# A change to a kernel

A Trainium2 kernel in raw Bass. Each change is traced through the code before it is run; then its result is given, and at the end why.

## The inputs

From the reference program:

~~~python
kernel_name = 'mk_adaln_ffn_d1_seqx_r2_bef02c'
_drawn_inputs = setup_inputs
def setup_inputs(seed: int=0):
    np.random.seed(seed)
    _w = jnp.asarray
    def _rec_inputs():
        import jax
        import jax.numpy as jnp
        _rk = jax.random.key(seed)
        x = -0.000125 + 0.9999 * jax.random.normal(jax.random.fold_in(_rk, 1), (8, 512, 2048), jnp.float32)
        _lenS = 512 - jax.random.randint(jax.random.fold_in(_rk, 7), (8,), 0, max(1, 512 // 4) + 1, jnp.int32)
        _lenS2 = 512 - jax.random.randint(jax.random.fold_in(_rk, 8), (8,), 0, max(1, 512 // 4) + 1, jnp.int32)
        itok_B_3_7 = jax.random.randint(jax.random.fold_in(_rk, 11), (8,), 3, 8, jnp.int32)
        return (x, itok_B_3_7)
    x, itok_B_3_7 = _rec_inputs()
    def _L0_cond_setup():
        import jax, jax.numpy as jnp
        import numpy as np
        RANK = 16
        ALPHA = 16.0
        SCALING = ALPHA / RANK
        N_ADAPTERS = 8
        IN_F = 2048
        OUT_F = 2048
        BATCH = 4
        SEQ = 1024
        key = jax.random.key(seed)
        kx, ka, kb, ki = jax.random.split(key, 4)
        x = jax.random.normal(kx, (BATCH, SEQ, IN_F), dtype=jnp.float32)
        A = jax.random.normal(ka, (N_ADAPTERS, OUT_F, RANK), dtype=jnp.float32) * 0.02
        B = jax.random.normal(kb, (N_ADAPTERS, RANK, IN_F), dtype=jnp.float32) * 0.02
        adapter_ids = jax.random.randint(ki, (BATCH,), 0, N_ADAPTERS, dtype=jnp.int32)
        return {'x': x, 'A': A, 'B': B, 'adapter_ids': adapter_ids}
    _L0_cond_all = _L0_cond_setup()
    _L0_cond_in = {k: v for k, v in _L0_cond_all.items() if k in ('A', 'B')}
    del _L0_cond_all
    def _L0_ffn_setup():
        import jax, jax.numpy as jnp
        import numpy as np
        TOP_K = 2
        SCALING = 32.0 / 64.0
        key = jax.random.key(seed)
        ks = jax.random.split(key, 6)
        Bsz, S, Din, Dout, R, E = (4, 1024, 2048, 2048, 64, 16)
        x = jax.random.normal(ks[0], (Bsz, S, Din), dtype=jnp.float32)
        base_w = jax.random.normal(ks[1], (Dout, Din), dtype=jnp.float32) * 0.02
        base_b = jax.random.normal(ks[2], (Dout,), dtype=jnp.float32) * 0.02
        A = jax.random.normal(ks[3], (R, Din), dtype=jnp.float32) * (1.0 / np.sqrt(Din))
        B = jax.random.normal(ks[4], (E, Dout, R), dtype=jnp.float32) * 0.02
        router_w = jax.random.normal(ks[5], (E, Din), dtype=jnp.float32) * 0.02
        return {'x': x, 'base_w': base_w, 'base_b': base_b, 'A': A, 'B': B, 'router_w': router_w}
    _L0_ffn_all = _L0_ffn_setup()
    _L0_ffn_in = {k: v for k, v in _L0_ffn_all.items() if k in ('base_w', 'base_b', 'A', 'B', 'router_w')}
    del _L0_ffn_all
    return {'x': x, 'itok_B_3_7': itok_B_3_7, 'L0_cond_A': _L0_cond_in['A'], 'L0_cond_B': _L0_cond_in['B'], 'L0_ffn_base_w': _L0_ffn_in['base_w'], 'L0_ffn_base_b': _L0_ffn_in['base_b'], 'L0_ffn_A': _L0_ffn_in['A'], 'L0_ffn_B': _L0_ffn_in['B'], 'L0_ffn_router_w': _L0_ffn_in['router_w']}
def setup_inputs(seed=0):
    import zlib
    import numpy as np
    out = dict(_drawn_inputs(seed))
    spreads = {}
    factors = {'L0_ffn_base_b': 2.768, 'L0_ffn_A': 8.0, 'L0_ffn_B': 8.0, 'L0_ffn_router_w': 8.0}
    for name, (base, spread) in spreads.items():
        noise = np.random.default_rng([zlib.crc32(name.encode()), seed]).standard_normal(out[name].shape)
        drawn = base * np.exp(spread * noise) if base else spread * noise
        out[name] = jnp.asarray(drawn.astype(out[name].dtype))
    for name, factor in factors.items():
        out[name] = (out[name] * factor).astype(out[name].dtype)
    return out
~~~

## The kernel

This version passes the check below. Parts that the changes do not touch are left out, as marked.

~~~python
from contextlib import ExitStack
import concourse.bass as bass
from concourse import mybir
F32 = mybir.dt.float32
F32R = mybir.dt.float32r
I32 = mybir.dt.int32
U32 = mybir.dt.uint32
ALU = mybir.AluOpType
ACT = mybir.ActivationFunctionType
AX = mybir.AxisListType
P = 128
BANK = 512
RING = 4
XRING = 8
def adaln_ffn(nc, x, itok, cond_A, cond_B, base_w, base_b, ffn_A, ffn_B, router_w, out):
    NB, T, D = x.shape
    NAD, _, RK = cond_A.shape
    E, O, R = ffn_B.shape
    NT = T // P
    NC = D // BANK
    KD = D // P
    KC = KD // NC
    OC = O // BANK
    EH = E // 2
    NP = E // 2
    MT = OC * NT
    assert T == BANK and NB * RK == P and NAD * RK == P and 2 * R == P and EH * RK == P and D == O
    W_GROUPS = O // (NT * P)
    NW = W_GROUPS * KD
    TB_R, TB = 2 * RK, 3 * RK
    SQ = 32
    RS = (R + E + SQ - 1) // SQ
    NQ = P // SQ
    XD = D // NQ // 2
    BK = 2 * RK
    ET = BANK // P
    EG = 4
    GROUPS = E // EG * OC
    PER_C = E // EG
    KH = KD // 2
    PIECES = 2 * W_GROUPS
    WB = 4
    x_v = x.rearrange("b (t p) d -> b p t d", p=P)
    out_v = out.rearrange("b (t p) d -> b p t d", p=P)
    w_q = base_w.rearrange("(g t l) (q d) -> g q l t d", t=BANK // SQ, l=SQ, q=NQ)
    bexp_v = ffn_B.rearrange("(i a q) (c p t) r -> c q i p a (t r)", q=2, a=EG, c=OC, t=ET)
    condb_v = cond_B.rearrange("n k d -> (n k) d").rearrange("(t l) (q d) -> q l t d", l=SQ, q=NQ)
    ffna_v = ffn_A.rearrange("(t l) (q d) -> q l t d", l=SQ, q=NQ)
    x_0 = x[0].rearrange("(t l) (q d) -> q l t d", l=SQ, q=NQ)
    x_q = x.rearrange("b (t l) (q g d) -> b g q l t d", l=SQ, q=NQ, g=2)
    condA_q = cond_A.rearrange("n (q a l r) k -> n q l a (r k)", q=NQ, l=SQ, r=2)
    with ExitStack() as ctx:
        def sb(name, shape, dt=F32):
            return ctx.enter_context(nc.sbuf_tensor(name, shape, dt))
        def sem(name):
            return ctx.enter_context(nc.semaphore(name))
        def f32(ap):
            return ap.bitcast(F32)
        g_dram = nc.dram_tensor("g_hilo", (2, P, O), F32, kind="Internal").ap()
        xbuf = [sb(f"xbuf{q}", [P, NT, D]) for q in range(2)]
        xres = xbuf[1]
        xquad = xbuf[0][:, :, :].rearrange("p t d -> p (t d)").rearrange("p (g t d) -> p g t d", g=2, d=XD)
        bexpT = sb("bexpT", [P, OC, NP, BANK])
        with (nc.sbuf_tensor("early", [P, 2, KD // RING, BANK], F32) as early,
              nc.sbuf_tensor("early_u", [P, 2, 2, EG, ET * R], F32) as early_u):
            wT = early[:, 0, :, :]
            e_early = [early_u[:, q, l, :, :] for q, l in ((1, 0), (1, 1), (0, 1))]
            a_t = early[:, 1, :, :].rearrange("p l o -> p (l o)").rearrange("p (s m) -> p s m", s=KD)
        h_r = sb("h_r", [P, 2, 2, 2, BANK], F32R)
        u_r = sb("u_r", [P, 2, 2, 2, T], F32R)
        sbx_r = sb("sbx_r", [P, 2, T], F32R)
        gm_r = sb("gm_r", [P, O], F32R)
        xT = sb("xT", [P, XRING, T])
# ... lines 74 to 97 left out
        def carve(at, n):
            return flat[:, at:at + n]
        conda_q = carve(0, D).rearrange("p (n a f) -> p n a f", n=NAD, f=2 * RK)
        condb_q = carve(D, D).rearrange("p (t d) -> p t d", t=P // SQ)
        ffna_q = carve(2 * D, RS * BANK).rearrange("p (t d) -> p t d", t=RS)
        ffnaT = carve(3 * D, KD * RS * SQ).rearrange("p (s m) -> p s m", s=KD)
        xquad0 = carve(4 * D, 4 * D).rearrange("p (t d) -> p t d", d=BANK)
        e_in = e_early + [xT[:, XRING // 2:XRING // 2 + 2, :].rearrange("p a t -> p (a t)")
                          .rearrange("p (a m) -> p a m", a=EG)]
        w_in = [xbuf[b][:, :, :].rearrange("p t d -> p (t d)").rearrange("p (h t d) -> p h t d", h=2, d=XD)[:, h]
                for b, h in ((1, 0), (1, 1), (0, 0), (0, 1))]
        bias_n = xT[:, XRING // 2:, :].rearrange("p a t -> p (a t)")
        bT_all = xT[:, 0:XRING // 2, :].rearrange("p a t -> p (a t)").rearrange("p (j n k) -> p j n k", n=NAD, k=RK)
        grT = tmp[0:E, :, :].rearrange("e a t -> e (a t)").rearrange("e (b g k) -> e b g k", b=NB, k=RK)
        g_out = [f32(u_r[:, 0, 0, :, :])] * (W_GROUPS - 1) + [tmp[:, :, :]]
        ps = ctx.enter_context(nc.psum_tensor("ps", [P, 8, BANK], F32))
        HB, ACC, MISC, BXB = 2, 4, 6, 7
        s_const, s_idn, s_masks, s_iota = sem("const"), sem("idn"), sem("masks"), sem("iota")
        s_tok, s_conda, s_condb, s_small, s_bias = sem("tok"), sem("conda"), sem("condb"), sem("small"), sem("bias")
        s_load = [sem(f"w_loaded{k}") for k in range(WB)]
        s_ein = [sem(f"expert_in{k}") for k in range(4)]
        s_ef, s_ec = sem("experts_flipped"), sem("experts_copied")
        s_store = [sem(f"store{c}") for c in range(OC)]
        s_xres = [sem(f"xres{c}") for c in range(NC)]
        s_x0 = sem("x0_loaded")
        s_xquad = [sem(f"xquad{g}") for g in range(2)]
        s_gst, s_gm = sem("g_stored"), [sem(f"gm{c}") for c in range(NC)]
        s_biashi, s_biaslo = sem("bias_hi"), sem("bias_lo")
        s_a = sem("a_copied")
        s_wt, s_wmm = sem("w_transposed"), sem("w_used")
        s_ghi, s_glo = sem("g_hi"), sem("g_lo")
        s_fat, s_bT, s_bsel = sem("ffna_transposed"), sem("b_transposed"), sem("b_selected")
        s_sm, s_grs, s_sel, s_table = sem("ga_gr"), sem("gr_copied"), sem("gr_spread"), sem("table_done")
        s_cur = sem("cur")
        s_xe, s_bxq = sem("x_transposed"), sem("bx_products")
# ... lines 133 to 140 left out
        DVE_PER_FRONT = 17
        def need(eng, s, v):
            if v > 0:
                eng.wait_ge(s, v)
        class Batch:
            def __init__(self, n):
                self.n, self.half, self.q = n, n // 2, n % 2
        def batches(step):
            for n in range(NB):
                step(Batch(n), Batch(n + 1) if n + 1 < NB else None)
        def is_last(f):
            return f.n + 1 >= NB
        X_AT = {38 + i: (2 * i, 2 * i + 1) for i in range(8)}
        BX_AFTER = {42: 4, 46: 8}
        SLOT_AT = {47: 8, 49: 9, 52: 10, 54: 11, 56: 12, 59: 13, 61: 14}
        SLOT_LAG = 2
        GA_AFTER, SEL_AFTER = 21, 24
        AT_AT, BT_AT, FA_AT, GA_AT, SEL_AT = 3, 12, 20, 23, 27
        H_AFTER = 61
        E_AT = {18: 0, 21: 1, 24: 2, 27: 3, 31: 4, 35: 5, 39: 6, 43: 7, 48: 8, 52: 9, 55: 10, 59: 11}
        E_LATE = {0: 12, 1: 13, 3: 14, 5: 15}
        E_SLOT = (0, 1, 2, 0, 1, 2, 0, 1, 2, 0, 1, 3, 0, 1, 0, 1)
        E_FIRST, E_FRESH, EIN_AT = 3, 11, 48
        GHI_AT, GLO_AT = 17, 19
        PIECE_AT = {4: 4, 12: 5, 20: 6, 28: 7}
        X0_AT, XRES_AT, XQ_AT = 4, 52, 60
        EB = 0
        def e_where(g):
            return g // PER_C, g // 2 % 2, g % 2
        def e_users(g):
            return [k for k in range(g) if E_SLOT[k] == E_SLOT[g]]
        def e_next(g):
            return [k for k in range(g + 1, GROUPS) if E_SLOT[k] == E_SLOT[g]][:1]
        def load_experts(eng, g):
            c, q, i = e_where(g)
            if e_users(g):
                eng.wait_ge(s_ef, e_users(g)[-1] + 1)
            elif g == E_FRESH:
                eng.wait_ge(s_bxq, KD)
            eng.dma_start(e_in[E_SLOT[g]], bexp_v[c, q, i]).then_inc(s_ein[E_SLOT[g]], 16)
        def load_small(eng, qs):
            for q in qs:
                eng.dma_start(ffna_q[q * SQ:(q + 1) * SQ, 0:R // SQ, :], ffna_v[q]).then_inc(s_small, 16)
                eng.dma_start(ffna_q[q * SQ:q * SQ + E, R // SQ, :], router_w[:, q * BANK:(q + 1) * BANK])\
                   .then_inc(s_small, 16)
        def load_cond_b(eng, qs):
            for q in qs:
                eng.dma_start(condb_q[q * SQ:(q + 1) * SQ], condb_v[q]).then_inc(s_condb, 16)
        T_AT = {m: (2 * m, 2 * m + 1) for m in range(8)}
        BX_BEFORE = {4: range(0, 8), 8: range(8, 16)}
        REFILL_AT = {4: 0, 8: 1}
        H_LO_AT = 1
        BXP_AT = 8
        SPREAD_AT, MAX_AT, EXP_AT, TOP_AT, COMB_AT, COMBK_AT = 9, 9, 9, 10, 11, 12
        CT_AT = UP_AT = {13: 0, 14: 1}
        def load_xquad(eng, b, g, qs):
            for q in qs:
                eng.dma_start(xquad[q * SQ:(q + 1) * SQ, g], x_q[b, g, q]).then_inc(s_xquad[g], 16)
        def load_x0(eng, qs):
            for q in qs:
                eng.dma_start(xquad0[q * SQ:(q + 1) * SQ], x_0[q]).then_inc(s_x0, 16)
        def load_w(eng, n, qs):
            need(eng, s_wt, (n - WB + 1) * KH)
            for q in qs:
                eng.dma_start(w_in[n % WB][q * SQ:(q + 1) * SQ], w_q[n // 2, q, :, :, n % 2 * XD:(n % 2 + 1) * XD])\
                   .then_inc(s_load[n % WB], 16)
        def load_xres(eng, b, c):
            eng.dma_start(xres[:, :, c * BANK:(c + 1) * BANK],
                          x_v[b, :, :, c * BANK:(c + 1) * BANK]).then_inc(s_xres[c], 16)
        def xquad_free(eng, f, g):
            eng.wait_ge(s_xe, f.n * KD + (g + 1) * KD // 2)
        def load_cond_a(eng, ns):
            for n in ns:
                for q in range(NQ):
                    eng.dma_start(conda_q[q * SQ:(q + 1) * SQ, n, :, :], condA_q[n, q]).then_inc(s_conda, 16)
        def adapter(eng, b):
            return eng.value_load(tok[0:1, b:b + 1], min_val=0, max_val=NAD - 1)
        block = ctx.enter_context(nc.Block())
        @block.sync
        def _(sp):
            def store_g(g):
                sp.wait_ge(s_glo, g + 1)
                sp.dma_start(g_dram[:, :, g * BANK:(g + 1) * BANK].rearrange("l p o -> p l o"),
                             g_out[g]).then_inc(s_gst, 16)
            def load_gm(b, c):
                for rep in range(2):
                    for l in range(2):
                        row = (2 * rep + l) * RK
                        sp.dma_start(f32(gm_r[row:row + RK, c * BANK:(c + 1) * BANK]),
                                     g_dram[l, b * RK:(b + 1) * RK, c * BANK:(c + 1) * BANK]).then_inc(s_gm[c], 16)
            load_w(sp, 0, (0, 1))
            for row in (64, 96):
                sp.dma_start(bias_n[row:row + 1, :], base_b.rearrange("(a o) -> a o", a=1)).then_inc(s_bias, 16)
            load_cond_a(sp, range(0, NAD // 2))
            load_w(sp, 1, (0, 1))
            load_cond_b(sp, (0, 1))
            load_experts(sp, 0)
            sp.wait_ge(s_const, 1)
            load_small(sp, (0, 1))
            load_w(sp, 2, (0, 1))
            load_experts(sp, 1)
            load_w(sp, 3, (0, 1))
            load_experts(sp, 2)
            load_w(sp, 4, (0, 1))
            load_x0(sp, (0, 1))
            load_w(sp, 5, (0, 1))
            store_g(0)
            load_w(sp, 6, (0, 1))
            load_w(sp, 7, (0, 1))
            store_g(1)
            sp.wait_ge(s_gst, 32)
            for c in range(2):
                load_gm(0, c)
            sp.wait_ge(s_wt, 6 * KH)
            for c in range(0, OC, 2):
                load_xres(sp, 0, c)
            store_g(2)
            sp.wait_ge(s_wt, 7 * KH)
            load_xquad(sp, 1, 0, (0, 1))
            sp.wait_ge(s_gst, 48)
            load_gm(0, 2)
            sp.wait_ge(s_wt, 8 * KH)
            load_xquad(sp, 1, 1, (0, 1))
            store_g(3)
            sp.wait_ge(s_gst, 64)
            load_gm(0, 3)
            def step(b, f):
                for c in range(OC):
                    if f is None and c == OC - 1:
                        for t in range(NT):
                            sp.wait_ge(s_out, b.n * MT + NT * c + t + 1)
                            sp.dma_start(out_v[b.n, :, t, c * BANK:(c + 1) * BANK],
                                         xres[:, t, c * BANK:(c + 1) * BANK]).then_inc(s_store[c], 16)
                        continue
                    if f is not None and c < 2 and not is_last(f):
# ... lines 276 to 278 left out
                    sp.dma_start(out_v[b.n, :, :, c * BANK:(c + 1) * BANK],
                                 xres[:, :, c * BANK:(c + 1) * BANK]).then_inc(s_store[c], 16)
                    if f is None:
                        continue
# ... lines 283 to 292 left out
                sp.wait_ge(s_store[c], 16 * NB + (16 * (NT - 1) if c == OC - 1 else 0))
        @block.gpsimd
        def _(pool):
            pool.memset(ffna_q[:, R // SQ, :], 0.0).then_inc(s_const, 1)
            pool.wait_ge(s_const, 1)
            pool.memset(ident[:, :], 0.0).then_inc(s_idn, 1)
            pool.wait_ge(s_idn, 1)
            pool.affine_select(out=ident[:, :], in_=ident[:, :], compare_op=ALU.not_equal, fill=1.0, base=0,
                               pattern=[[-1, P]], channel_multiplier=1).then_inc(s_idn, 1)
            fills = [(f32(gm_r[64:P, :]), 0.0), (table[:, :, :], 0.0), (f32(sbx_r[64:P, :, :]), 1.0)]
            pool.wait_ge(s_idn, 2)
            for n, (where, value) in enumerate(fills):
                pool.memset(where, value).then_inc(s_const, 1)
                pool.wait_ge(s_const, n + 2)
            pool.iota(iota_e[:, :], [[1, E]], base=0, channel_multiplier=0,
                      allow_small_or_imprecise_dtypes=True).then_inc(s_iota, 1)
            pool.wait_ge(s_iota, 1)
            pool.wait_ge(s_tok, 16)
            ids = [adapter(pool, b) for b in range(NB)]
            pool.wait_ge(s_bias, 32)
            for n, row in enumerate((64, 96)):
                pool.tensor_copy(gm_r[row:row + 1, :], bias_n[row:row + 1, :]).then_inc(s_biashi, 1)
                pool.wait_ge(s_biashi, n + 1)
            pool.tensor_tensor(gm_r[96:97, :], bias_n[96:97, :], f32(gm_r[96:97, :]), ALU.subtract)\
                .then_inc(s_biaslo, 1)
            pool.wait_ge(s_bT, KC)
            pool.wait_ge(s_biaslo, 1)
            for b in range(NB):
                pool.tensor_copy(bT[:, :, b // 2, b % 2 * RK:(b % 2 + 1) * RK],
                                 bT_all[:, :, bass.ds(ids[b], 1), :].rearrange("p j n k -> p j (n k)"))\
                    .then_inc(s_bsel, 1)
            def front(f):
                pool.wait_ge(s_table, 4)
                need(pool, s_h, (f.n - 1) * 2 * OC)
                need(pool, s_lg, f.n - 1)
                pool.tensor_copy(cur[:, f.q, :], table[:, f.n, :]).then_inc(s_cur, 1)
                pool.wait_ge(s_cur, f.n + 1)
                pool.wait_ge(s_sbhi, f.n + 1)
                pool.tensor_tensor(sbx_r[32:64, f.q, :], bx[32:64, :], f32(sbx_r[32:64, f.q, :]), ALU.subtract)\
                    .then_inc(s_sblo, 1)
                pool.wait_ge(s_sblo, f.n + 1)
                if f.n == 0:
                    pool.wait_ge(s_ef, E_FRESH)
                for h in range(2):
                    pool.wait_ge(s_uhi, f.n * 2 + h + 1)
                    pool.tensor_tensor(u_r[:, f.q, 1, h, :], tmp[:, h, :], f32(u_r[:, f.q, 0, h, :]),
                                       ALU.subtract).then_inc(s_ulo, 1)
            pool.wait_ge(s_biaslo, 1)
            front(Batch(0))
            def step(b, f):
                if f is not None:
                    front(f)
            batches(step)
        @block.scalar
        def _(act):
            def copy(dst, src):
                return act.activation(dst, src, ACT.Copy)
            act.dma_start(tok[:, :], itok.rearrange("(a b) -> a b", a=1)).then_inc(s_tok, 16)
            load_w(act, 0, (2, 3))
            load_cond_a(act, range(NAD // 2, NAD))
            load_w(act, 1, (2, 3))
            load_cond_b(act, (2, 3))
            act.wait_ge(s_const, 1)
            load_small(act, (2, 3))
            load_w(act, 2, (2, 3))
            load_w(act, 3, (2, 3))
            act.wait_ge(s_idn, 2)
            act.activation(mx[:, 0:1], ident[:, 0:1], ACT.Copy)
            def copy_experts(g):
                act.wait_ge(s_ef, g + 1)
                for k in e_next(g):
                    load_experts(act, k)
                for at, there, count in ((0, s_a, NB), (0, s_bT, KC), (1, s_fat, 2), (1, s_sm, 1),
                                         (2, s_xe, KD)):
                    if g == PER_C * at:
                        act.wait_ge(there, count)
                c, q, i = e_where(g)
                src = ps[:, EB:EB + 2, :].rearrange("p b o -> p (b o)")\
                    .rearrange("p (a h m) -> p a m h", a=EG, h=2)
                dst = bexpT[q * R:(q + 1) * R, c, i * EG:(i + 1) * EG, :].rearrange("r a (m h l) -> r l a m h", h=2, l=2)
                for l in range(2):
                    ins = copy(dst[:, l], src[l * R:(l + 1) * R])
                ins.then_inc(s_ec, 1)
            def g_hi(g):
                act.wait_ge(s_wmm, (g + 1) * KD)
                need(act, s_gst, 16 * g)
                if g == W_GROUPS - 1:
                    act.wait_ge(s_ulo, 2)
                copy(g_out[g][:, 0, :].bitcast(F32R), ps[:, ACC + g % 2, :]).then_inc(s_ghi, 1)
            def h_hi(b, c):
                for h in range(2):
                    act.wait_ge(s_h, (b.n * OC + c) * 2 + h + 1)
                    if h == 0:
                        need(act, s_acc, (b.n * OC + c - 1) * NT)
                    copy(h_r[:, c % 2, 0, h, :], ps[:, HB + h, :]).then_inc(s_hhi, 1)
            def slot(f, m, refill=True):
                if refill and m in REFILL_AT and not is_last(f):
                    xquad_free(act, f, REFILL_AT[m])
                    load_xquad(act, f.n + 1, REFILL_AT[m], range(NQ // 2, NQ))
                if m == BXP_AT:
                    act.wait_ge(s_bxq, f.n * KD + KD)
                    if f.n == 1:
                        act.wait_ge(s_gst, 16 * W_GROUPS)
                    need(act, s_ulo, f.n * 2)
                    copy(bxp, ps[:, BXB, :]).then_inc(s_bxp, 1)
                if m == EXP_AT:
                    act.wait_ge(s_lm, f.n + 1)
                    act.activation(ex[:, :, :], ex[:, :, :], ACT.Exp).then_inc(s_exp, 1)
                if m == SPREAD_AT:
                    act.wait_ge(s_rep, f.n + 1)
                    need(act, s_up, f.n * 2)
                    need(act, s_sblo, f.n)
                    copy(bx[:, :], ps[:, BXB, :]).then_inc(s_bx, 1)
                    act.wait_ge(s_bx, f.n + 1)
                    need(act, s_acc, (f.n - 1) * MT)
                    copy(sbx_r[0:64, f.q, :], bx[0:64, :]).then_inc(s_sbhi, 1)
                if m == COMBK_AT:
                    act.wait_ge(s_comb, f.n + 1)
                    for a in range(2):
                        copy(combk[:, 2 * a:2 * a + 2].rearrange("p t e k -> p (t e) k"),
                             comb[:, 2 * a:2 * a + 2].rearrange("p t e -> p (t e)").unsqueeze(2)
                             .to_broadcast([P, 2 * E, RK])).then_inc(s_combk, 1)
                if m in UP_AT:
                    h = UP_AT[m]
                    act.wait_ge(s_up, f.n * 2 + h + 1)
                    if f.n == 1:
                        act.wait_ge(s_ef, GROUPS)
                    copy(u_r[:, f.q, 0, h, :], tmp[:, h, :]).then_inc(s_uhi, 1)
            first = Batch(0)
            for n in range(NW):
                if n in PIECE_AT:
                    load_w(act, PIECE_AT[n], (2, 3))
                if n == X0_AT:
                    load_x0(act, (2, 3))
                if n == EIN_AT:
                    load_experts(act, E_FRESH)
                if n == XRES_AT:
                    act.wait_ge(s_wt, 6 * KH)
                    for c in range(1, OC, 2):
                        load_xres(act, 0, c)
                if n == XQ_AT:
                    act.wait_ge(s_wt, 7 * KH)
                    load_xquad(act, 1, 0, (2, 3))
                if n == NW - 1:
                    act.wait_ge(s_wt, NW)
                    load_xquad(act, 1, 1, (2, 3))
                if n >= GHI_AT and n % KD == GHI_AT % KD:
                    g_hi(n // KD - 1)
                if n in E_AT:
                    copy_experts(E_AT[n])
                if n in SLOT_AT:
                    if SLOT_AT[n] in UP_AT:
                        act.wait_ge(s_gst, 16 * (W_GROUPS - 1))
                    slot(first, SLOT_AT[n], False)
            g_hi(W_GROUPS - 1)
            act.wait_ge(s_wmm, NW)
            h_hi(first, 0)
            def step(b, f):
                for c in range(OC):
                    for t in range(NT):
                        if t == H_LO_AT:
                            if c < OC - 1:
                                h_hi(b, c + 1)
                            elif f is not None:
                                h_hi(f, 0)
                        if b.n == 0 and c * NT + t in E_LATE:
                            copy_experts(E_LATE[c * NT + t])
                        if f is not None:
                            slot(f, c * NT + t)
            batches(step)
        @block.vector
        def _(dve):
# ... lines 465 to 475 left out
            def take_a():
                dve.wait_ge(s_conda, 16 * NAD * NQ)
                for b in range(NB):
                    dve.tensor_copy(a_t[:, :, b * RK:(b + 1) * RK].rearrange("p (a r) k -> p a r k", r=2),
                                    conda_q[:, bass.ds(ids[b], 1), :, :]
                                    .rearrange("p n a (r k) -> p (n a) r k", r=2)).then_inc(s_a, 1)
            def ffna_transposes():
                dve.wait_ge(s_small, 2 * NQ * 16)
                by_r = ffna_q.rearrange("p t (a l r) -> p r a t l", l=SQ, r=2)
                to_r = ffnaT.rearrange("p (a r) (t l) -> p r a t l", r=2, l=SQ)
                for r in range(2):
                    dve.transpose(to_r[:, r], by_r[:, r]).then_inc(s_fat, 1)
            def w_transpose(n):
                g, s = n // KD, n % KD
                piece = n // KH
                if n % KH == 0:
                    dve.wait_ge(s_load[piece % WB], (piece // WB + 1) * NQ * 16)
                need(dve, s_wmm, n - RING + 1)
                if n == 0:
                    dve.wait_ge(s_const, 1)
                src = w_in[piece % WB].rearrange("p t (a l r) -> p a r t l", l=SQ, r=2)[:, n % KH // 2, n % 2]
                dve.transpose(wT[:, n % RING, :].rearrange("p (t l) -> p t l", l=SQ), src).then_inc(s_wt, 1)
            def b_transposes():
                dve.wait_ge(s_condb, 16 * NQ)
                for i in range(KC):
                    dve.transpose(bT_all[:, 4 * i:4 * i + 4, :, :].rearrange("p j n k -> p j (n k)")
                                  .rearrange("p j (t l) -> p j t l", l=SQ),
                                  condb_q[:, :, i * P:(i + 1) * P].rearrange("p t (j l) -> p j t l", l=SQ))\
                       .then_inc(s_bT, 1)
            def take_ga():
                dve.wait_ge(s_const, 3)
                dve.wait_ge(s_sm, 1)
                ga = ps[:, MISC, 0:P].rearrange("p (b k) -> p b k", b=NB)
# ... lines 509 to 513 left out
            def take_sel():
# ... lines 515 to 517 left out
                for q in range(2):
                    dve.tensor_scalar(to_q[:, q], by_q[:, q], mask[:, q:q + 1], None, ALU.mult)\
                       .then_inc(s_table, 1)
            def g_lo(g):
                dve.wait_ge(s_ghi, g + 1)
                dve.tensor_tensor(g_out[g][:, 1, :].bitcast(F32R), ps[:, ACC + g % 2, :], g_out[g][:, 0, :],
                                  ALU.subtract).then_inc(s_glo, 1)
            def h_lo(b, c):
                for h in range(2):
# ... lines 527 to 529 left out
            def x_transpose(f, j):
                g, i = j // (KD // 2), j % (KD // 2)
                if f.n == 0:
                    src = xquad0[:, :, j * SQ:(j + 1) * SQ]
                    if j == 0:
                        dve.wait_ge(s_x0, NQ * 16)
                else:
                    src = xquad[:, g, :, i * SQ:(i + 1) * SQ]
                    if i == 0:
                        dve.wait_ge(s_xquad[g], f.n * NQ * 16)
                if j == 0:
                    need(dve, s_ct, f.n * 2)
                if f.n == 1 and j == XRING // 2:
                    dve.wait_ge(s_ef, E_FRESH + 1)
                need(dve, s_bxq, f.n * KD + j - XRING + 1)
                dve.transpose(xT[:, j % XRING, :].rearrange("p (t l) -> p t l", l=SQ), src).then_inc(s_xe, 1)
            def slot(f, m, x_too=True):
                base = f.n * DVE_PER_FRONT
                at = {MAX_AT: 0, TOP_AT: 1, COMB_AT: 10}.get(m, 0)
                count = [at]
                def link(ins):
                    count[0] += 1
                    return ins.then_inc(s_dve, 1)
                def after(n=None):
                    dve.wait_ge(s_dve, base + (count[0] if n is None else n))
                def wide(ap):
                    return ap.unsqueeze(2).to_broadcast([P, NT, E])
                for j in T_AT.get(m, ()) if x_too else ():
                    x_transpose(f, j)
                if m == MAX_AT:
                    dve.wait_ge(s_lg, f.n + 1)
                    lg = ps[:, MISC, 0:NT * E].rearrange("p (t e) -> p t e", t=NT)
                    link(dve.tensor_reduce(mx[:, :], lg, AX.X, ALU.max))
                    after()
                    dve.tensor_tensor(ex[:, :, :], lg, wide(mx[:, :]), ALU.subtract).then_inc(s_lm, 1)
                if m == TOP_AT:
                    dve.wait_ge(s_exp, f.n + 1)
                    link(dve.tensor_reduce(ssum[:, :], ex[:, :, :], AX.X, ALU.add))
                    after()
                    link(dve.reciprocal(rs[:, :], ssum[:, :]))
                    after()
                    link(dve.tensor_tensor(ex[:, :, :], ex[:, :, :], wide(rs[:, :]), ALU.mult))
                    after()
                    dve.sem_inc(s_gate, 1)
                    for t in range(NT):
                        link(dve.max(top[:, t, :], ex[:, t, :]))
                    after()
                    dve.sem_inc(s_gate, 1)
                    for t in range(NT):
                        ins = dve.max_index(topi[:, t, :], top[:, t, :], ex[:, t, :])
                        if t == NT - 1:
                            link(ins)
                    link(dve.scalar_tensor_tensor(out=rs[:, :], in0=top[:, :, 0], scalar=1e-6, in1=top[:, :, 1],
                                                  op0=ALU.add, op1=ALU.add))
                if m == COMB_AT:
                    after()
                    link(dve.reciprocal(ssum[:, :], rs[:, :]))
                    link(dve.tensor_copy(topf[:, :, :], topi[:, :, 0:2]))
                    after()
                    link(dve.tensor_tensor(wt2[:, :, :], top[:, :, 0:2],
                                           ssum[:, :].unsqueeze(2).to_broadcast([P, NT, 2]), ALU.mult))
                    iota_w = iota_e[:, :].unsqueeze(1).to_broadcast([P, NT, E])
                    for k in range(2):
                        link(dve.tensor_tensor(sel[:, :, k, :], iota_w, wide(topf[:, :, k]), ALU.is_equal))
                    after()
                    for k in range(2):
                        link(dve.tensor_tensor(sel[:, :, k, :], sel[:, :, k, :], wide(wt2[:, :, k]), ALU.mult))
                    after()
                    dve.tensor_tensor(comb[:, :, :], sel[:, :, 0, :], sel[:, :, 1, :], ALU.add).then_inc(s_comb, 1)
                if m in UP_AT:
                    h = UP_AT[m]
                    dve.wait_ge(s_ct, f.n * 2 + h + 1)
                    dve.wait_ge(s_bx, f.n + 1)
                    need(dve, s_ulo, f.n * 2 - 2 + h + 1)
                    dve.tensor_tensor(tmp[:, h, :], ps[:, (MISC, BXB)[h], :], bx[:, :], ALU.mult).then_inc(s_up, 1)
            first = Batch(0)
            for n in range(NW):
# ... lines 607 to 615 left out
                if n == SEL_AT:
                    take_sel()
                for j in X_AT.get(n, ()):
                    if j == 0:
                        dve.wait_ge(s_bsel, NB)
                    if j == XRING // 2:
                        dve.wait_ge(s_biaslo, 1)
                    x_transpose(first, j)
                if n >= GLO_AT and n % KD == GLO_AT % KD:
                    g_lo(n // KD - 1)
                if n - SLOT_LAG in SLOT_AT:
                    slot(first, SLOT_AT[n - SLOT_LAG], False)
            g_lo(W_GROUPS - 1)
            h_lo(first, 0)
            def step(b, f):
                for c in range(OC):
                    for t in range(NT):
                        m = c * NT + t
                        if t == H_LO_AT:
                            if c < OC - 1:
                                h_lo(b, c + 1)
                            elif f is not None:
                                h_lo(f, 0)
                        if f is not None and m == MT - 1:
                            slot(f, m)
                        dve.wait_ge(s_acc, b.n * MT + m + 1)
                        if t == 0:
                            dve.wait_ge(s_xres[c], b.n * 16 + 16)
                        xs = xres[:, t, c * BANK:(c + 1) * BANK]
                        dve.tensor_tensor(xs, ps[:, ACC + t % 2, :], xs, ALU.add).then_inc(s_out, 1)
                        if f is not None and m < MT - 1:
                            slot(f, m)
            batches(step)
        @block.tensor
        def _(pe):
            pe.wait_ge(s_idn, 2)
            def flip(bank, at, src, n=P):
                return pe.transpose(ps[:, bank, at:at + n], src, ident[0:n, 0:n])
            def w_product(n):
                g, s = n // KD, n % KD
                if n == 0:
                    pe.wait_ge(s_a, NB)
                if s == 0:
                    need(pe, s_glo, g - 1)
                pe.wait_ge(s_wt, n + 1)
                pe.matmul(ps[:, ACC + g % 2, :], a_t[:, s, :], wT[:, n % RING, :], start=(s == 0),
                          stop=(s == KD - 1)).then_inc(s_wmm, 1)
            def expert_flips(g):
                pe.wait_ge(s_ein[E_SLOT[g]], 16 * (len(e_users(g)) + 1))
                need(pe, s_ec, g)
                for k in range(2 * EG):
                    ins = flip(EB + k // 4, k % 4 * P, e_in[E_SLOT[g]][:, k // 2, k % 2 * P:(k % 2 + 1) * P])
                ins.then_inc(s_ef, 1)
            def ga_products():
                pe.wait_ge(s_fat, 2)
# ... lines 671 to 708 left out
            def bx_products(f, m):
                for j in BX_BEFORE.get(m, ()):
                    if j == 0:
                        need(pe, s_up, f.n * 2)
                        pe.wait_ge(s_bsel, NB)
                    pe.wait_ge(s_xe, f.n * KD + j + 1)
                    at = j % NQ * SQ
                    pe.matmul(ps[at:at + BK, BXB, :], bT[:, j, f.half, :], xT[:, j % XRING, :],
                              start=(j < NQ), stop=(j >= KD - NQ)).then_inc(s_bxq, 1)
            def slot(f, m):
                if m == SPREAD_AT:
                    pe.wait_ge(s_bxp, f.n + 1)
                    pe.wait_ge(s_cur, f.n + 1)
                    for t in range(NT):
                        ins = pe.matmul(ps[:, MISC, t * E:(t + 1) * E], bxp[:, t * P:(t + 1) * P],
                                        cur[:, f.q, TB_R:TB_R + E], start=True, stop=True)
                    ins.then_inc(s_lg, 1)
                    pe.matmul(ps[:, BXB, :], spread[:, f.q, :], bxp,
                              start=True, stop=True).then_inc(s_rep, 1)
                if m in CT_AT:
                    h = CT_AT[m]
                    pe.wait_ge(s_combk, f.n * 2 + 2)
                    if h == 1:
                        pe.wait_ge(s_bx, f.n + 1)
                    for t in range(NT):
                        w = combk[:, t, h * EH:(h + 1) * EH, :].rearrange("p e k -> p (e k)")
                        ins = flip((MISC, BXB)[h], t * P, w)
                    ins.then_inc(s_ct, 1)
            pe.wait_ge(s_masks, 4)
            first = Batch(0)
            for n in range(NW):
# ... lines 740 to 750 left out
                if n == H_AFTER:
                    h_products(first, 0)
            pe.wait_ge(s_glo, W_GROUPS)
            def step(b, f):
                for c in range(OC):
                    if c < OC - 1:
                        h_products(b, c + 1)
                    elif f is not None:
                        h_products(f, 0)
                    if f is not None:
                        bx_products(f, c * NT)
                    for t in range(NT):
                        tile_products(b, c, t)
                        if b.n == 0 and c * NT + t in E_LATE:
                            expert_flips(E_LATE[c * NT + t])
                        if f is not None:
                            slot(f, c * NT + t)
            batches(step)
_INS = ["x", "itok_B_3_7", "L0_cond_A", "L0_cond_B", "L0_ffn_base_w", "L0_ffn_base_b", "L0_ffn_A", "L0_ffn_B",
        "L0_ffn_router_w"]
def kernel(**inputs):
# ... lines 772 to 776 left out
    for name in _INS:
        a = np.ascontiguousarray(inputs[name])
        arrays[f"in_{name}"] = a
        args.append(nc.dram_tensor(f"in_{name}", a.shape, mybir.dt.from_np(a.dtype), kind="ExternalInput").ap())
    shape = inputs["x"].shape
    args.append(nc.dram_tensor("out_0", shape, F32, kind="ExternalOutput").ap())
# ... lines 783 to 786 left out
~~~

## The check

Each version is built for the chip and then run in the instruction-level simulator with its race detector on. The run must end, and the outputs must be finite and agree with the reference within bounds. A version can fail by a data race, a semaphore race, a deadlock, NaN or inf, wrong values, a read of memory that it has not written, or a refusal by the build. The simulator fills memory that was never written with NaN and refuses most reads of bytes that still belong to an earlier tile.

## Change 1, to the kernel above

~~~diff
--- before.py
+++ after.py
@@ -10,7 +10,7 @@
 AX = mybir.AxisListType
 P = 128
 BANK = 512
-RING = 4
+RING = 8
 XRING = 8
 def adaln_ffn(nc, x, itok, cond_A, cond_B, base_w, base_b, ffn_A, ffn_B, router_w, out):
     NB, T, D = x.shape
@@ -26,7 +26,8 @@
     MT = OC * NT
     assert T == BANK and NB * RK == P and NAD * RK == P and 2 * R == P and EH * RK == P and D == O
     W_GROUPS = O // (NT * P)
-    NW = W_GROUPS * KD
+    PIECES = 2 * W_GROUPS
+    NW = PIECES * KD
     TB_R, TB = 2 * RK, 3 * RK
     SQ = 32
     RS = (R + E + SQ - 1) // SQ
@@ -37,12 +38,11 @@
     EG = 4
     GROUPS = E // EG * OC
     PER_C = E // EG
-    KH = KD // 2
-    PIECES = 2 * W_GROUPS
     WB = 4
+    WN = BANK // 2
     x_v = x.rearrange("b (t p) d -> b p t d", p=P)
     out_v = out.rearrange("b (t p) d -> b p t d", p=P)
-    w_q = base_w.rearrange("(g t l) (q d) -> g q l t d", t=BANK // SQ, l=SQ, q=NQ)
+    w_q = base_w.rearrange("(g t l) (q d) -> g q l t d", t=WN // SQ, l=SQ, q=NQ)
     bexp_v = ffn_B.rearrange("(i a q) (c p t) r -> c q i p a (t r)", q=2, a=EG, c=OC, t=ET)
     condb_v = cond_B.rearrange("n k d -> (n k) d").rearrange("(t l) (q d) -> q l t d", l=SQ, q=NQ)
     ffna_v = ffn_A.rearrange("(t l) (q d) -> q l t d", l=SQ, q=NQ)
@@ -61,7 +61,7 @@
         xres = xbuf[1]
         xquad = xbuf[0][:, :, :].rearrange("p t d -> p (t d)").rearrange("p (g t d) -> p g t d", g=2, d=XD)
         bexpT = sb("bexpT", [P, OC, NP, BANK])
-        with (nc.sbuf_tensor("early", [P, 2, KD // RING, BANK], F32) as early,
+        with (nc.sbuf_tensor("early", [P, 2, RING, WN], F32) as early,
               nc.sbuf_tensor("early_u", [P, 2, 2, EG, ET * R], F32) as early_u):
             wT = early[:, 0, :, :]
             e_early = [early_u[:, q, l, :, :] for q, l in ((1, 0), (1, 1), (0, 1))]
@@ -104,7 +104,7 @@
         xquad0 = carve(4 * D, 4 * D).rearrange("p (t d) -> p t d", d=BANK)
         e_in = e_early + [xT[:, XRING // 2:XRING // 2 + 2, :].rearrange("p a t -> p (a t)")
                           .rearrange("p (a m) -> p a m", a=EG)]
-        w_in = [xbuf[b][:, :, :].rearrange("p t d -> p (t d)").rearrange("p (h t d) -> p h t d", h=2, d=XD)[:, h]
+        w_in = [xbuf[b][:, :, :].rearrange("p t d -> p (t d)").rearrange("p (h t d) -> p h t d", h=2, d=BANK)[:, h]
                 for b, h in ((1, 0), (1, 1), (0, 0), (0, 1))]
         bias_n = xT[:, XRING // 2:, :].rearrange("p a t -> p (a t)")
         bT_all = xT[:, 0:XRING // 2, :].rearrange("p a t -> p (a t)").rearrange("p (j n k) -> p j n k", n=NAD, k=RK)
@@ -114,12 +114,12 @@
         HB, ACC, MISC, BXB = 2, 4, 6, 7
         s_const, s_idn, s_masks, s_iota = sem("const"), sem("idn"), sem("masks"), sem("iota")
         s_tok, s_conda, s_condb, s_small, s_bias = sem("tok"), sem("conda"), sem("condb"), sem("small"), sem("bias")
-        s_load = [sem(f"w_loaded{k}") for k in range(WB)]
+        s_load = [[sem(f"w_loaded{k}_half{h}") for k in range(WB)] for h in range(2)]
         s_ein = [sem(f"expert_in{k}") for k in range(4)]
         s_ef, s_ec = sem("experts_flipped"), sem("experts_copied")
         s_store = [sem(f"store{c}") for c in range(OC)]
         s_xres = [sem(f"xres{c}") for c in range(NC)]
-        s_x0 = sem("x0_loaded")
+        s_x0 = [sem(f"x0_loaded_half{h}") for h in range(2)]
         s_xquad = [sem(f"xquad{g}") for g in range(2)]
         s_gst, s_gm = sem("g_stored"), [sem(f"gm{c}") for c in range(NC)]
         s_biashi, s_biaslo = sem("bias_hi"), sem("bias_lo")
@@ -150,20 +150,19 @@
                 step(Batch(n), Batch(n + 1) if n + 1 < NB else None)
         def is_last(f):
             return f.n + 1 >= NB
-        X_AT = {38 + i: (2 * i, 2 * i + 1) for i in range(8)}
-        BX_AFTER = {42: 4, 46: 8}
-        SLOT_AT = {47: 8, 49: 9, 52: 10, 54: 11, 56: 12, 59: 13, 61: 14}
-        SLOT_LAG = 2
-        GA_AFTER, SEL_AFTER = 21, 24
-        AT_AT, BT_AT, FA_AT, GA_AT, SEL_AT = 3, 12, 20, 23, 27
-        H_AFTER = 61
-        E_AT = {18: 0, 21: 1, 24: 2, 27: 3, 31: 4, 35: 5, 39: 6, 43: 7, 48: 8, 52: 9, 55: 10, 59: 11}
-        E_LATE = {0: 12, 1: 13, 3: 14, 5: 15}
-        E_SLOT = (0, 1, 2, 0, 1, 2, 0, 1, 2, 0, 1, 3, 0, 1, 0, 1)
-        E_FIRST, E_FRESH, EIN_AT = 3, 11, 48
-        GHI_AT, GLO_AT = 17, 19
-        PIECE_AT = {4: 4, 12: 5, 20: 6, 28: 7}
-        X0_AT, XRES_AT, XQ_AT = 4, 52, 60
+        X_AT = {80 + 2 * i: (2 * i, 2 * i + 1) for i in range(8)}
+        BX_AFTER = {88: 4, 96: 8}
+        SLOT_AT = {98: 8, 102: 9, 107: 10, 110: 11, 113: 12, 118: 13, 122: 14}
+        SLOT_LAG = 4
+        GA_AFTER, SEL_AFTER = 42, 48
+        AT_AT, BT_AT, FA_AT, GA_AT, SEL_AT = 6, 24, 40, 46, 54
+        H_AFTER = 122
+        E_AT = {12: 0, 20: 1, 30: 2, 38: 3, 50: 4, 58: 5, 66: 6, 74: 7, 97: 8, 104: 9, 111: 10, 119: 11}
+        E_LATE = {0: 12, 1: 13, 2: 14, 5: 15}
+        E_SLOT = (0, 1, 2, 0, 1, 2, 0, 1, 2, 0, 1, 3, 0, 1, 3, 0)
+        E_FIRST, E_FRESH, EIN_AT = 3, 11, 98
+        GHI_AT, GLO_AT = 34, 38
+        XRES_AT, XQ_AT = 104, 120
         EB = 0
         def e_where(g):
             return g // PER_C, g // 2 % 2, g % 2
@@ -198,12 +197,11 @@
                 eng.dma_start(xquad[q * SQ:(q + 1) * SQ, g], x_q[b, g, q]).then_inc(s_xquad[g], 16)
         def load_x0(eng, qs):
             for q in qs:
-                eng.dma_start(xquad0[q * SQ:(q + 1) * SQ], x_0[q]).then_inc(s_x0, 16)
+                eng.dma_start(xquad0[q * SQ:(q + 1) * SQ], x_0[q]).then_inc(s_x0[q // 2], 16)
         def load_w(eng, n, qs):
-            need(eng, s_wt, (n - WB + 1) * KH)
+            need(eng, s_wt, (n - WB + 1) * KD)
             for q in qs:
-                eng.dma_start(w_in[n % WB][q * SQ:(q + 1) * SQ], w_q[n // 2, q, :, :, n % 2 * XD:(n % 2 + 1) * XD])\
-                   .then_inc(s_load[n % WB], 16)
+                eng.dma_start(w_in[n % WB][q * SQ:(q + 1) * SQ], w_q[n, q]).then_inc(s_load[q // 2][n % WB], 16)
         def load_xres(eng, b, c):
             eng.dma_start(xres[:, :, c * BANK:(c + 1) * BANK],
                           x_v[b, :, :, c * BANK:(c + 1) * BANK]).then_inc(s_xres[c], 16)
@@ -232,18 +230,9 @@
             for row in (64, 96):
                 sp.dma_start(bias_n[row:row + 1, :], base_b.rearrange("(a o) -> a o", a=1)).then_inc(s_bias, 16)
             load_cond_a(sp, range(0, NAD // 2))
-            load_w(sp, 1, (0, 1))
-            load_cond_b(sp, (0, 1))
-            load_experts(sp, 0)
-            sp.wait_ge(s_const, 1)
-            load_small(sp, (0, 1))
-            load_w(sp, 2, (0, 1))
-            load_experts(sp, 1)
-            load_w(sp, 3, (0, 1))
-            load_experts(sp, 2)
-            load_w(sp, 4, (0, 1))
+            for n in range(1, 6):
+                load_w(sp, n, (0, 1))
             load_x0(sp, (0, 1))
-            load_w(sp, 5, (0, 1))
             store_g(0)
             load_w(sp, 6, (0, 1))
             load_w(sp, 7, (0, 1))
@@ -251,15 +240,15 @@
             sp.wait_ge(s_gst, 32)
             for c in range(2):
                 load_gm(0, c)
-            sp.wait_ge(s_wt, 6 * KH)
+            sp.wait_ge(s_wt, 6 * KD)
             for c in range(0, OC, 2):
                 load_xres(sp, 0, c)
             store_g(2)
-            sp.wait_ge(s_wt, 7 * KH)
+            sp.wait_ge(s_wt, 7 * KD)
             load_xquad(sp, 1, 0, (0, 1))
             sp.wait_ge(s_gst, 48)
             load_gm(0, 2)
-            sp.wait_ge(s_wt, 8 * KH)
+            sp.wait_ge(s_wt, 8 * KD)
             load_xquad(sp, 1, 1, (0, 1))
             store_g(3)
             sp.wait_ge(s_gst, 64)
@@ -293,12 +282,14 @@
                 sp.wait_ge(s_store[c], 16 * NB + (16 * (NT - 1) if c == OC - 1 else 0))
         @block.gpsimd
         def _(pool):
+            load_w(pool, 0, (2, 3))
             pool.memset(ffna_q[:, R // SQ, :], 0.0).then_inc(s_const, 1)
             pool.wait_ge(s_const, 1)
             pool.memset(ident[:, :], 0.0).then_inc(s_idn, 1)
             pool.wait_ge(s_idn, 1)
             pool.affine_select(out=ident[:, :], in_=ident[:, :], compare_op=ALU.not_equal, fill=1.0, base=0,
                                pattern=[[-1, P]], channel_multiplier=1).then_inc(s_idn, 1)
+            load_w(pool, 1, (2, 3))
             fills = [(f32(gm_r[64:P, :]), 0.0), (table[:, :, :], 0.0), (f32(sbx_r[64:P, :, :]), 1.0)]
             pool.wait_ge(s_idn, 2)
             for n, (where, value) in enumerate(fills):
@@ -309,18 +300,25 @@
             pool.wait_ge(s_iota, 1)
             pool.wait_ge(s_tok, 16)
             ids = [adapter(pool, b) for b in range(NB)]
+            load_w(pool, 2, (2, 3))
+            load_w(pool, 3, (2, 3))
             pool.wait_ge(s_bias, 32)
             for n, row in enumerate((64, 96)):
                 pool.tensor_copy(gm_r[row:row + 1, :], bias_n[row:row + 1, :]).then_inc(s_biashi, 1)
                 pool.wait_ge(s_biashi, n + 1)
             pool.tensor_tensor(gm_r[96:97, :], bias_n[96:97, :], f32(gm_r[96:97, :]), ALU.subtract)\
                 .then_inc(s_biaslo, 1)
+            load_w(pool, 4, (2, 3))
             pool.wait_ge(s_bT, KC)
             pool.wait_ge(s_biaslo, 1)
             for b in range(NB):
                 pool.tensor_copy(bT[:, :, b // 2, b % 2 * RK:(b % 2 + 1) * RK],
                                  bT_all[:, :, bass.ds(ids[b], 1), :].rearrange("p j n k -> p j (n k)"))\
                     .then_inc(s_bsel, 1)
+            load_w(pool, 5, (2, 3))
+            load_x0(pool, (2, 3))
+            for n in range(6, PIECES):
+                load_w(pool, n, (2, 3))
             def front(f):
                 pool.wait_ge(s_table, 4)
                 need(pool, s_h, (f.n - 1) * 2 * OC)
@@ -348,14 +346,13 @@
             def copy(dst, src):
                 return act.activation(dst, src, ACT.Copy)
             act.dma_start(tok[:, :], itok.rearrange("(a b) -> a b", a=1)).then_inc(s_tok, 16)
-            load_w(act, 0, (2, 3))
             load_cond_a(act, range(NAD // 2, NAD))
-            load_w(act, 1, (2, 3))
-            load_cond_b(act, (2, 3))
+            load_cond_b(act, range(NQ))
             act.wait_ge(s_const, 1)
-            load_small(act, (2, 3))
-            load_w(act, 2, (2, 3))
-            load_w(act, 3, (2, 3))
+            load_experts(act, 0)
+            load_small(act, range(NQ))
+            for g in range(1, E_FIRST):
+                load_experts(act, g)
             act.wait_ge(s_idn, 2)
             act.activation(mx[:, 0:1], ident[:, 0:1], ACT.Copy)
             def copy_experts(g):
@@ -374,7 +371,7 @@
                     ins = copy(dst[:, l], src[l * R:(l + 1) * R])
                 ins.then_inc(s_ec, 1)
             def g_hi(g):
-                act.wait_ge(s_wmm, (g + 1) * KD)
+                act.wait_ge(s_wmm, (g + 1) * 2 * KD)
                 need(act, s_gst, 16 * g)
                 if g == W_GROUPS - 1:
                     act.wait_ge(s_ulo, 2)
@@ -420,24 +417,20 @@
                     copy(u_r[:, f.q, 0, h, :], tmp[:, h, :]).then_inc(s_uhi, 1)
             first = Batch(0)
             for n in range(NW):
-                if n in PIECE_AT:
-                    load_w(act, PIECE_AT[n], (2, 3))
-                if n == X0_AT:
-                    load_x0(act, (2, 3))
                 if n == EIN_AT:
                     load_experts(act, E_FRESH)
                 if n == XRES_AT:
-                    act.wait_ge(s_wt, 6 * KH)
+                    act.wait_ge(s_wt, 6 * KD)
                     for c in range(1, OC, 2):
                         load_xres(act, 0, c)
                 if n == XQ_AT:
-                    act.wait_ge(s_wt, 7 * KH)
+                    act.wait_ge(s_wt, 7 * KD)
                     load_xquad(act, 1, 0, (2, 3))
                 if n == NW - 1:
                     act.wait_ge(s_wt, NW)
                     load_xquad(act, 1, 1, (2, 3))
-                if n >= GHI_AT and n % KD == GHI_AT % KD:
-                    g_hi(n // KD - 1)
+                if n >= GHI_AT and n % (2 * KD) == GHI_AT % (2 * KD):
+                    g_hi(n // (2 * KD) - 1)
                 if n in E_AT:
                     copy_experts(E_AT[n])
                 if n in SLOT_AT:
@@ -487,13 +480,13 @@
                     dve.transpose(to_r[:, r], by_r[:, r]).then_inc(s_fat, 1)
             def w_transpose(n):
                 g, s = n // KD, n % KD
-                piece = n // KH
-                if n % KH == 0:
-                    dve.wait_ge(s_load[piece % WB], (piece // WB + 1) * NQ * 16)
+                if s == 0:
+                    for half in range(2):
+                        dve.wait_ge(s_load[half][g % WB], (g // WB + 1) * NQ // 2 * 16)
                 need(dve, s_wmm, n - RING + 1)
                 if n == 0:
                     dve.wait_ge(s_const, 1)
-                src = w_in[piece % WB].rearrange("p t (a l r) -> p a r t l", l=SQ, r=2)[:, n % KH // 2, n % 2]
+                src = w_in[g % WB].rearrange("p t (a l r) -> p a r t l", l=SQ, r=2)[:, s // 2, s % 2]
                 dve.transpose(wT[:, n % RING, :].rearrange("p (t l) -> p t l", l=SQ), src).then_inc(s_wt, 1)
             def b_transposes():
                 dve.wait_ge(s_condb, 16 * NQ)
@@ -532,7 +525,8 @@
                 if f.n == 0:
                     src = xquad0[:, :, j * SQ:(j + 1) * SQ]
                     if j == 0:
-                        dve.wait_ge(s_x0, NQ * 16)
+                        for half in range(2):
+                            dve.wait_ge(s_x0[half], NQ // 2 * 16)
                 else:
                     src = xquad[:, g, :, i * SQ:(i + 1) * SQ]
                     if i == 0:
@@ -621,8 +615,8 @@
                     if j == XRING // 2:
                         dve.wait_ge(s_biaslo, 1)
                     x_transpose(first, j)
-                if n >= GLO_AT and n % KD == GLO_AT % KD:
-                    g_lo(n // KD - 1)
+                if n >= GLO_AT and n % (2 * KD) == GLO_AT % (2 * KD):
+                    g_lo(n // (2 * KD) - 1)
                 if n - SLOT_LAG in SLOT_AT:
                     slot(first, SLOT_AT[n - SLOT_LAG], False)
             g_lo(W_GROUPS - 1)
@@ -656,10 +650,10 @@
                 if n == 0:
                     pe.wait_ge(s_a, NB)
                 if s == 0:
-                    need(pe, s_glo, g - 1)
+                    need(pe, s_glo, g // 2 - 1)
                 pe.wait_ge(s_wt, n + 1)
-                pe.matmul(ps[:, ACC + g % 2, :], a_t[:, s, :], wT[:, n % RING, :], start=(s == 0),
-                          stop=(s == KD - 1)).then_inc(s_wmm, 1)
+                pe.matmul(ps[:, ACC + g // 2 % 2, g % 2 * WN:(g % 2 + 1) * WN], a_t[:, s, :], wT[:, n % RING, :],
+                          start=(s == 0), stop=(s == KD - 1)).then_inc(s_wmm, 1)
             def expert_flips(g):
                 pe.wait_ge(s_ein[E_SLOT[g]], 16 * (len(e_users(g)) + 1))
                 need(pe, s_ec, g)
~~~

### Trace

**Step 1. The hunks in order.**
- `RING` 4 to 8. This touches the `wT` ring.
- `PIECES` moves up and `NW = PIECES * KD` = 128. `KH` goes, and `WN` = 256 arrives.
- `w_q` has t=8: eight groups of 256 rows.
- `early` becomes `[P, 2, RING, WN]`.
- `w_in` is viewed with d=512.
- `s_load` becomes two halves of four semaphores, and `s_x0` becomes two.
- The schedule tables are rewritten for 128 trips: `X_AT`, `SLOT_AT`, `E_AT`, `E_LATE` and `E_SLOT` among them. `E_SLOT` now ends `3, 0, 1, 3, 0`, and `E_LATE` puts expert 14 at 2 (it was 3).
- `load_x0` and `load_w` use the new semaphores and the new `KD` threshold.
- SP issues pieces 1 to 5 in one loop and drops its cond_B, small and expert loads.
- Pool issues quarters 2 and 3 of `load_w` and `load_x0`.
- Activation issues all of cond_B and small, and experts 0 to 2.
- `g_hi` waits for `(g + 1) * 2 * KD`.
- `w_transpose`, `x_transpose` (the `s_x0` wait), the `g_lo` timing and `w_product` are adjusted.

**Step 2. Do the weight shapes fit?** `early` holds 2·8·256 = 4096 floats, as 2·4·512 did. `early[:, 1]` is 2048 floats, which is `a_t` of 16 × 128. `w_q[n, q]` is 32 × 8 × 512. `w_in` splits 8192 floats into 2 × 8 × 512. In `w_transpose`, 512 columns give a=8, l=32, r=2, and `[:, s // 2, s % 2]` yields 8 × 32 = 256 values, the width of one `wT` slot. The contraction index is 512q + 64a + 2l + r, which agrees with `condA_q`'s `(q a l r)`. Shapes and order agree.

**Step 3. Weight semaphores.** Piece 0: each half semaphore gets two increments of 16, and the wait is (0+1)·4//2·16 = 32. Piece 4: 2·4//2·16 = 64. Piece 7 uses slot 3 and also waits for 64. Reuse: piece 4 needs `s_wt` ≥ 16, after slot 0's sixteen transposes. Piece 7 needs 64, after piece 3. Half 0 comes only from SP and half 1 only from Pool, so no wait mixes queues. For ring reuse, trip 8 needs `s_wmm` ≥ 1 and trip 127 needs ≥ 120. Both are the exact count for eight slots.

**Step 4. Can two accumulation groups in one bank damage each other?** `w_product` writes columns 0:256 for even g and 256:512 for odd g of bank `ACC + g // 2 % 2`. The Trainium skill, in its PSUM page, says that `first_mm` clears bits over the bank, not data. Group 0 finishes at s=15 before group 1 starts, and matmuls complete in program order, so the first half keeps its sum. At g=4 the bank is reused, and `need(pe, s_glo, 1)` covers the reader. At g=6 the value is 2. `g_hi(0)` waits for 32 products and `g_hi(3)` for 128. This holds.

**Step 5. Does the new issue order deadlock?** Pool's `load_w(pool, 4, ...)` waits for `s_wt` ≥ 16 before the `s_bT` wait. DVE reaches 16 transposes without the Pool copies; `s_bsel` is needed only at trip 80. Activation's `copy_experts(0)` at 12 waits for `s_bT`, which by `BT_AT` is due near DVE trip 24. DVE trip 24 needs `s_wmm` ≥ 17. If PE's flips follow `E_AT` (those lines are left out), expert 1 would stop PE near product 20, past 17. Expert 8's copy at 97 needs `s_xe` ≥ 16, and the last `X_AT` is 94. `EIN_AT` = 98 needs `s_bxq` = 16, with `BX_AFTER` at 96. The printed lines give no cycle.

**Step 6. Early and expert buffers.** Slots 0 to 2 are in `early_u`. Slot 2's last user is still expert 8, below the 11 that Pool's `front` waits for before it writes the low half. Slots 0 and 1 last serve experts 15 and 12 or 13. Batch 1's `u_r` copy waits for `s_ef` ≥ `GROUPS`, which covers them. Slot 3 remains: `xT[:, 4:6]`.

**Step 7. Who uses slot 3, and what keeps batch 1's transposes away?** The entries of `E_SLOT` equal to 3 are now g=11 and g=14; before, only g=11. In `copy_experts(11)`, `e_next(11)` is `[14]`, so Activation runs `load_experts(act, 14)`. That waits for `s_ef` ≥ 12 and then sends a DMA into `xT[:, 4:6]`.

DVE writes the same bytes in `x_transpose(f, j)` for f.n=1 and j=4, 5. Its guard is unchanged: `if f.n == 1 and j == XRING // 2: dve.wait_ge(s_ef, E_FRESH + 1)`, again 12. The ring wait is `need(dve, s_bxq, 16 + 4 - 8 + 1)` = 13, already met because expert 11's load waited for 16. Nothing here waits for `s_ein[3]` ≥ 32 or `s_ef` ≥ 15.

**Step 8. Could another wait order them indirectly?** In the first step, b.n=0 and f.n=1. `T_AT[2]` = (4, 5), so DVE runs these transposes in `slot(f, 2)`, just after the addition that waits for `s_acc` ≥ 3. On PE, trip m=2 runs `tile_products(b, 0, 2)` and then `expert_flips(14)`, since `E_LATE[2]` is 14. The body of `tile_products` is left out, but the call precedes the flips and its third tile meets the DVE wait, so its completion says nothing about later flips. `h_lo(b, 1)` is at t=1, and its products are issued at the top of c=0, earlier still. j=0's `s_ct` ≥ 2 belongs to batch 0. The reverse direction is no better: `expert_flips(14)` waits for `s_ein[3]` ≥ 32 and `s_ec` ≥ 14, neither of which follows DVE's j=4 write.

So the read by PE of `e_in[3]` and the DVE write of `xT[:, 4, :]` are unordered. Before the change slot 3 had one user, and 12 covered it.

**Step 9. Remaining places.** `s_condb` and `s_small` are now raised by Activation alone, and DVE waits for their totals. `ffna_q`'s zero fill still precedes `load_small` through `s_const`. `xquad0` receives 32 + 32 on separate semaphores, and both are waited for. Pool's DMAs move plain float32 between DRAM and SBUF, which is legal. No second fault appears in the printed lines.

**Step 10. Weighing.** The `xT[:, 4:6]` overlap exists on every schedule as a missing order. It may also spoil expert 14, but the race detector should meet the unordered accesses before the outputs are compared. The forecast is a data race between expert 14's flips and batch 1's x transposes.

Verdict before the run: it fails with a data race (chance of passing: 4 in 100).

### Result

The version failed with a data race.

~~~text
RaceCondition: Single-core race (core 0)
READ(xT) without proper synchronization with prior op WRITE(xT) which is DVE instruction #207, but this READ is only synchronized with DVE instructions through #198.
Prior Instruction I-1684 : DVE StreamTranspose wait:S[bx_products]>=13 out=[dt.float32@xT_set+2048:[[4096, 128], [1, 512]]] in=[dt.float32@xbuf0_set+128:[[8192, 128], [256, 16], [1, 32]]]  update:S[x_transposed]++1
Current Instruction I-3152 :  PE Matmult wait:S[experts_copied]>=14 out=[dt.float32@ps_set:[[4096, 128], [1, 128]]] in=[dt.float32@ident_set:[[128, 128], [1, 128]], dt.float32@xT_set+2048:[[4096, 128], [1, 128]]] start_tensor_calc=True stop_tensor_calc=True is_transpose=True tile_size=(128, 128) tile_position=(0, 0) 
~~~

## Trying a fix

Steps 7 and 8 found this. The message's write is batch 1's j=4 transpose into `xT_set+2048`, reading `xbuf0_set+128`. Its read is `expert_flips(14)`, waiting for `experts_copied` 14. The repair must hold j=4 until slot 3's last user is flipped: `s_ef` at least 15, not 12.

~~~diff
--- before.py
+++ after.py
@@ -535,5 +535,5 @@
                     need(dve, s_ct, f.n * 2)
                 if f.n == 1 and j == XRING // 2:
-                    dve.wait_ge(s_ef, E_FRESH + 1)
+                    dve.wait_ge(s_ef, max(k for k in range(GROUPS) if E_SLOT[k] == E_SLOT[E_FRESH]) + 1)
                 need(dve, s_bxq, f.n * KD + j - XRING + 1)
                 dve.transpose(xT[:, j % XRING, :].rearrange("p (t l) -> p t l", l=SQ), src).then_inc(s_xe, 1)
~~~

The wait becomes 15, so DVE follows the flips, which follow the DMA through `s_ein[3]`. The flips need `s_ec` 14 from `copy_experts(13)` and the product before them; neither needs batch 1's j=4, and `bx_products` first asks for it at m=4, so no cycle appears. The later increment to 16 follows the counted ones on PE. Slots 0 to 2 keep valid guards. The remaining risk is a fault in later code that the early stop hid. Chance of passing: 88 in 100.

The patched version passed the check.

The pass confirms that the wait for 15 closes the reported race and brings no deadlock in the simulator; the patched version was not run on a chip. It cures the fault. `E_SLOT` and `E_LATE` stay as changed. Batch 1's transposes from j=4 on can no longer overlap the flipping of expert 14. The forecast's claim that the product before those flips does not need j=4 leaned partly on the left-out body of `tile_products`.

## Why change 1 failed

The later owner of a borrowed buffer may write it only after the last read by its last borrower. The rule comes from the code and the message. In the kernel before change 1, slot 3 had one user, expert 11, so the guard of 12 sufficed. By the code a chip could be harmed (not run): on some timings expert 14's data is overwritten before use.

The trace in hindsight. The forecast was right, and steps 7 and 8 decided it. Step 6 leaves "Slots 0 and 1 last serve experts 15 and 12 or 13" open where `E_SLOT` does not: slot 1's last user is 13. The conclusion stands, since `GROUPS` is 16. Step 5 leaned on left-out placement of the flips; the patched version's pass settles its deadlock doubt for the simulator. Step 8 also leaned on `tile_products`, whose body is not printed. No second fault showed in the run.

To carry over. When a slot table gives a borrowed buffer another user, check that the buffer's later owner waits for the slot's last user, not for a constant naming its first one.
